# A change to a kernel

A Trainium2 kernel in raw Bass. Each change is traced through the code before it is run; then its result is given, and at the end why.

## The inputs

From the reference program:

~~~python
kernel_name = 'mk_early_fusion_d1_tok_img1024_r4_c33859'
~~~

The reference program's inputs, by name, type and shape:

~~~text
x: float32 [8, 64, 256, 4]
txt: float32 [8, 128, 256]
L0_tok_Wq_w: float32 [64, 64]
L0_tok_Wq_b: float32 [64]
L0_tok_Wk_w: float32 [64, 64]
L0_tok_Wk_b: float32 [64]
L0_tok_Wv_w: float32 [64, 64]
L0_tok_Wv_b: float32 [64]
L0_tok_w_bias: float32 [256, 256]
L0_tok_out_w: float32 [256, 256]
L0_tok_out_b: float32 [256]
L0_tok_ln_g: float32 [256]
L0_tok_ln_b: float32 [256]
L0_tok_local_mask: bool [256, 256]
L0_attn_W_in: float32 [256, 1024]
L0_attn_conv_w: float32 [512, 4]
L0_attn_conv_b: float32 [512]
L0_attn_W_x: float32 [512, 48]
L0_attn_W_dt: float32 [16, 512]
L0_attn_b_dt: float32 [512]
L0_attn_A_log: float32 [512, 16]
L0_attn_D: float32 [512]
L0_attn_W_out: float32 [512, 256]
L0_attn_gamma: float32 [256]
L0_attn_beta: float32 [256]
L0_ffn_norm_w: float32 [256]
L0_ffn_w_macro: float32 [4, 256]
L0_ffn_w_micro: float32 [4, 2, 256]
L0_ffn_w1: float32 [8, 512, 256]
L0_ffn_w2: float32 [8, 256, 512]
~~~

## The kernel

This version passes the check below. Parts that the changes do not touch are left out, as marked.

~~~python
from contextlib import ExitStack
import concourse.bass as bass
from concourse import mybir
F32 = mybir.dt.float32
BF16 = mybir.dt.bfloat16
F16 = mybir.dt.float16
I32 = mybir.dt.int32
ACT = mybir.ActivationFunctionType
ALU = mybir.AluOpType
AX = mybir.AxisListType.X
P = 128
B, F, L, H = 8, 64, 256, 4
LT = 128
D = H * F
T = L + LT
TB = T // P
LB = L // P
KB = D // P
DIN = 2 * D
M = DIN // P
S = 16
R = D // 16
TAPS = 4
G, EPG = 4, 2
E = G * EPG
FF = 512
FB = FF // P
LOOPS = 2
NX = LOOPS * E
LOG = G + E
W_TOP = 2.0 ** 14
LN_EPS, RMS_EPS, TOP_EPS = 1e-5, 1e-6, 1e-9
ROWS = ("out_b", "ln_g", "ln_b", "gamma", "beta")
C_CONV, C_CONVB, C_BDT, C_D, C_A = 0, TAPS, TAPS + 1, TAPS + 2, TAPS + 3
CH = TAPS + 3 + S
BESIDE = [
# ... lines 37 to 44 left out
BETWEEN = 6
RING = 4
HALVES = 2
HM = M // HALVES
ON_POOL = tuple(range(S))
def schedule(mamba, experts):
    beside = [(at, name, k) for at, name, k in BESIDE if mamba]
    steps = [("load", 0)] if mamba else []
    def piece(name):
        return [(name, BETWEEN)] if mamba else []
    if not experts:
        order = [(name, k) for _, name, k in beside]
        for before, maxima in (("mix", 2), ("mix_out", 3), ("widen_x", 3)):
            for _ in range(maxima):
                order.insert(order.index((before, 0)), ("w1_max", sum(name == "w1_max" for name, _ in order)))
        order.insert(order.index(("widen_x", 0)), ("w1_scale", 0))
        at = order.index(("widen_z", 0)) + 1
        order[at:at] = [("widen_z", m) for m in range(1, M)]
        for e in range(E):
            order.insert(order.index(("decay", 2 * e)) + 1, ("w1_split", e))
        steps += order
    else:
        steps += [("logits", 0), ("shift", 0)] + [beside.pop(0)[1:] for _ in range(2 * mamba)]
        units = [("weigh", 0)]
        for n in range(1, NX + 1):
            ups = [("up", n, 0), ("up", n, 1)] if n < NX else []
            downs = [("down", n - 1, 0), ("down", n - 1, 1)]
            if n == E:
                gate = [("widen_z", m) for m in range(1, M)] if mamba else []
                units += downs + piece("scan_in") + [("square", 1)] + gate[:2] + [("route", 1)] + piece("scan_run")
                units += [("low", 1)] + gate[2:] + piece("scan_out") + ups[:1] + [("logits", 1), ("shift", 1)] + ups[1:]
                units += [("weigh", 1)]
            elif n == 3:
                units += ups + downs
            else:
                for j in range(2):
                    units += ups[j:j + 1] + downs[j:j + 1]
        units.append(("store", 0))
        done = 0
        for unit in units:
            while unit[0] in ("up", "down") and beside and beside[0][0] <= done:
                steps.append(beside.pop(0)[1:])
            steps.append(unit)
            done += unit[0] in ("up", "down")
        steps += [one[1:] for one in beside]
    steps = [one if len(one) == 2 else (one[0], one[1:]) for one in steps]
    if mamba:
        steps += [("up", (NX, 0)), ("up", (NX, 1)), ("handover", 0)]
    placed = []
    for name, k in steps:
        placed.append((name, k))
        if name == "scan" and (k != BETWEEN or not experts):
            placed += [("scan_in", k), ("scan_run", k), ("scan_out", k)]
            if k < S - 1:
                placed.append(("sum_y", k))
        if name == "scan_out":
            placed.append(("sum_y", k))
    return placed
def fusion_kernel(nc, x, txt, w_qkv, w_bias_t, mask_t, out_w, rows, w_in, chan, w_x, w_dt, w_out,
                  w_route, norm_w, w1, w2, ident, pick, lower, rows_c, out):
    with ExitStack() as ctx:
        def sb(name, shape, dt=F32):
            return ctx.enter_context(nc.sbuf_tensor(name, shape, dt))
        def pb(name, shape):
            return ctx.enter_context(nc.psum_tensor(name, shape, F32))
        sems = {}
        def sem(name):
            sems[name] = ctx.enter_context(nc.semaphore(name))
            return sems[name]
        W1 = sb("W1", [P, 2, E, KB, FF], F16)
        W2 = sb("W2", [P, E, FB, D])
        WIN = sb("WIN", [P, KB, 2 * DIN])
        WX = sb("WX", [P, M, P])
        WDT = sb("WDT", [R, DIN])
        WOUT = sb("WOUT", [P, M, D])
        OW = sb("OW", [P, KB, D])
        WQ = sb("WQ", [F + 1, 4 * F])
        EWT = sb("EWT", [P, LB, L])
        ROW = sb("ROW", [P, len(ROWS), D])
        CHAN = sb("CHAN", [P, M, CH])
        WRF = sb("WRF", [P, KB, LOG])
        WR = sb("WR", [P, 2, KB, LOG], F16)
        NW = sb("NW", [P, KB])
        WMAX = sb("WMAX", [P, E + 1, KB])
        TOPW = sb("TOPW", [P, 4])
        WSCALE = sb("WSCALE", [P, KB])
        UNSCALE = sb("UNSCALE", [P, 1])
        IDENT = sb("IDENT", [P, P])
        PICKF = sb("PICKF", [P, 2 * S])
        PICK = sb("PICK", [P, 2 * S], BF16)
        LOWER = sb("LOWER", [P, TB, G * G])
        HALF = sb("HALF", [P, TB])
        X = sb("X", [F + 1, H, L])
        YTT = sb("YTT", [P, KB, L])
# ... lines 139 to 141 left out
        STAT = sb("STAT", [P, TB, 6])
        MV = sb("MV", [P, TB, 2])
        VE = sb("VE", [P, TB])
        RSTD = sb("RSTD", [P, TB])
        U = sb("U", [P, M, T])
        SZ = sb("SZ", [P, M, T])
        DT = sb("DT", [64, T])
        BC3 = sb("BC3", [P, T], BF16)
        DEL = sb("DEL", [P, M, T])
        DU = sb("DU", [P, M, T])
        Y = sb("Y", [P, M, T])
        DA = sb("DA", [P, 2, M, T])
        CB = sb("CB", [P, RING, T])
        HS = sb("HS", [P, M, T])
        HC = sb("HC", [P, 2, M, T])
        XB, EX, CONV = DU, HS, HS
        OPE, LNO = HC[:, 0], HC[:, 1]
        scratch = HC[:, :, :, :].rearrange("p a m t -> p (a m t)")
        EK = scratch[:, 0:1024].rearrange("p (b n) -> p b n", b=LB)
        SG = scratch[:, 1024:1536].rearrange("p (b n) -> p b n", b=LB)
        RES = scratch[:, 1536:2048].rearrange("p (b n) -> p b n", b=LB)
        YT = scratch[:, 2048:2560].rearrange("p (b n) -> p b n", b=LB)
        DD = scratch[:, 2560:3072].rearrange("p (b n) -> p b n", b=LB)
        REST = scratch[:, 2048:2048 + T]
        HI = scratch[:, 2560:2560 + T // 2].bitcast(BF16)
        MASK = scratch[:, 0:LB * L].bitcast(I32).rearrange("p (b n) -> p b n", b=LB)
        H2 = sb("H2", [P, TB, D])
        Z = sb("Z", [P, TB, D])
        ZN = sb("ZN", [P, TB, D])
        OUT = scratch[:, 0:TB * D].rearrange("p (b n) -> p b n", b=TB)
        ZNT = sb("ZNT", [P, LOOPS, 2, KB, T], F16)
        HH = sb("HH", [P, 2, FB, T])
        STAGE = HH[:, :, :, :].rearrange("p a f t -> p (a f t)").rearrange("p (s k n) -> p s k n", s=3, k=KB)
        SS = sb("SS", [P, TB])
        SSE = sb("SSE", [P, TB])
        RMS = sb("RMS", [P, TB])
        LG = sb("LG", [P, TB, LOG])
        PR = sb("PR", [P, TB, LOG])
        MX = sb("MX", [P, TB, 1 + G])
        SM = sb("SM", [P, TB, 1 + G])
        RK = sb("RK", [P, 2, TB, G * G])
        RANK = sb("RANK", [P, TB, G])
        TOP = sb("TOP", [P, 5, TB, G])
        TS = sb("TS", [P, 2, TB])
        YS = sb("YS", [P, TB, D])
        COMB = sb("COMB", [P, LOOPS, TB, E])
        HP = pb("HP", [P, 2, 512])
        YP = pb("YP", [P, 2, 512])
        MP = pb("MP", [P, 4, 512])
        DB = MP[:, 0:2, :].rearrange("p b n -> p (b n)")[:, 0:HM * T]
        def states(k):
            return (HS[:, :, :], HC[:, 0], HC[:, 1])[k % 3]
        def y_out(tb):
            return YP[:, tb // 2, (tb % 2) * D:(tb % 2 + 1) * D]
        BANKS = (3, 0, 1, 3)
        GATE_BANK = (MP[:, 1, 0:T], HP[:, 0, 0:T], HP[:, 1, 0:T], YP[:, 0, 0:T])
        ZTP = (MP[:, 2:4], HP)
        LGP = YP[:, 1, D:D + TB * LOG]
        weights_in = ctx.enter_context(nc.semaphore("weights_in"))
        early_in = ctx.enter_context(nc.semaphore("early_in"))
        prepared_late = ctx.enter_context(nc.semaphore("prepared_late"))
        w2_in = ctx.enter_context(nc.semaphore("w2_in"))
        v_prep = ctx.enter_context(nc.semaphore("v_prep"))
        prepared = ctx.enter_context(nc.semaphore("prepared"))
        prep_chain = ctx.enter_context(nc.semaphore("prep_chain"))
        arrived = ctx.enter_context(nc.semaphore("arrived"))
        go = ctx.enter_context(nc.semaphore("go"))
        sp_seen = ctx.enter_context(nc.semaphore("sp_seen"))
        x_in = sem("x_in")
        txt_in = sem("txt_in")
        v_chain = sem("v_chain")
# ... lines 213 to 260 left out
        ms_made = [sem(f"ms_made{j}") for j in range(LOOPS)]
        rms_made = [sem(f"rms_made{j}") for j in range(LOOPS)]
        zn_made = [sem(f"zn_made{j}") for j in range(LOOPS)]
        zn_turned = [sem(f"zn_turned{j}") for j in range(LOOPS)]
        znt_high = [sem(f"znt_high{j}") for j in range(LOOPS)]
        znt_low = [sem(f"znt_low{j}") for j in range(LOOPS)]
        logits_done = [sem(f"logits_done{j}") for j in range(LOOPS)]
        lg_shifted = [sem(f"lg_shifted{j}") for j in range(LOOPS)]
        lg_exped = [sem(f"lg_exped{j}") for j in range(LOOPS)]
        weighed = [sem(f"weighed{j}") for j in range(LOOPS)]
        squares = sem("squares")
        z_made = sem("z_made")
        w1_in = [sem(f"w1_in{j}") for j in range(3)]
        w1_maxed = sem("w1_maxed")
        top_in, top_out = sem("top_in"), sem("top_out")
        w1_scaled = sem("w1_scaled")
        w1_timed = sem("w1_timed")
        w1_high, w1_low = sem("w1_high"), sem("w1_low")
        hidden = sem("hidden")
        silued = sem("silued")
        y_done = sem("y_done")
        y_scaled = sem("y_scaled")
        y_added = sem("y_added")
        out_made = sem("out_made")
        stored = sem("stored")
        first, last = min(s.num for s in sems.values()), max(s.num for s in sems.values())
        assert last - first + 1 == len(sems)
        def run(eng, emit, meet):
            emit(eng, 0, True, False)
            meet(eng, 0)
            with eng.Fori(1, B) as i:
                emit(eng, i, True, True)
                meet(eng, i)
            emit(eng, B, False, True)
        def meet(eng, i):
            eng.drain().then_inc(arrived, 1)
            eng.wait_ge(go, i + 1)
        EARLY = [(EWT[:, :, :], w_bias_t), (X[0:F, :, :], x[0]), (WQ[:, :], w_qkv), (ROW[:, :, :], rows)]
        LATER = [(IDENT[:, :], ident), (OW[:, :, :], out_w), (WIN[:, :, :], w_in), (CHAN[:, :, :], chan),
                 (WX[:, :, :], w_x), (WDT[:, :], w_dt), (PICKF[:, :], pick), (WRF[:, :, :], w_route),
                 (NW[:, :], norm_w), (WOUT[:, :, :], w_out), (LOWER[:, :, :], lower)]
        def weights_ready(eng):
            eng.wait_ge(weights_in, 16 * len(LATER))
        block = ctx.enter_context(nc.Block())
        @block.sync
        def _(sp):
# ... lines 307 to 311 left out
            def emit(eng, i, mamba, experts):
                for stage, _k in schedule(mamba, experts):
                    if stage == "load":
                        ti = txt[i] if isinstance(i, int) else txt[bass.ds(i, 1), :, :].rearrange("a t d -> (a t) d")
                        eng.dma_start(H1[:, LB, :], ti).then_inc(txt_in, 16)
                    if stage == "turn_mixed":
                        eng.wait_ge(proj_done, LB)
                        xi = x[i + 1] if isinstance(i, int) else \
                            x[bass.ds(i + 1, 1), :, :, :].rearrange("a c h l -> (a c) h l")
                        eng.dma_start(X[0:F, :, :], xi).then_inc(x_in, 16)
                    if stage in ("w1_max", "w1_split"):
                        n = _k + (E if stage == "w1_split" else 0)
                        if 3 <= n < E + 3:
                            eng.wait_ge(w1_maxed, n - 2)
# ... lines 326 to 332 left out
                    if stage == "delta":
                        for n in range(RING):
                            eng.dma_start(CB[:, n, :], rows_c[S + n:S + n + 1, :].to_broadcast([P, T])).then_inc(c_in[n], 16)
                    if stage == "scan" and 1 <= _k <= S - RING:
                        n = _k + RING - 1
                        eng.wait_ge(hc_made, _k)
                        eng.dma_start(CB[:, n % RING, :], rows_c[S + n:S + n + 1, :].to_broadcast([P, T]))\
                            .then_inc(c_in[n % RING], 16)
                    if stage == "mamba_out" and not experts:
                        eng.dma_start(W2[:, :, :, :], w2).then_inc(w2_in, 16)
                        eng.wait_ge(w2_in, 16)
                    if stage == "handover":
                        eng.wait_ge(x_in, 16)
                    if stage == "store":
                        eng.wait_ge(out_made, 1)
                        if isinstance(i, int):
                            oi = out[i - 1].rearrange("(b p) d -> p b d", p=P)
                        else:
                            oi = out[bass.ds(i - 1, 1), :, :].rearrange("a (b p) d -> p (a b) d", p=P)
                        eng.dma_start(oi, OUT[:, :, :]).then_inc(stored, 16)
                        eng.wait_ge(stored, 16)
            def meet_sp(eng, i):
                turn = i + 1 if isinstance(i, int) else eng.snap(i + 1)
                eng.sem_inc(arrived, 1)
                eng.wait_ge(go, turn)
                eng.sem_inc(sp_seen, 1)
            run(sp, emit, meet_sp)
        @block.tensor
        def _(pe):
            pe.wait_ge(prepared, 2)
            def stay_warm(bank, n):
                for _ in range(n):
                    nc.tensor.matmul(bank, W1[:, 0, 0, 0, 0:P], ZNT[:, 0, 0, 0, :], start=True, stop=True)
            pe.wait_ge(early_in, 16 * (len(EARLY) + 1))
            def emit(pe, i, mamba, experts):
                ahead = 1 if experts else NX
                def mix_matmul(out_, lhsT, rhs, k, n):
                    return nc.tensor.matmul(out_, lhsT, rhs, start=(k == 0), stop=(k == n - 1))
                def second_layer(n, half):
                    if n:
                        pe.wait_ge(silued, FB * (n + 1 - ahead))
                    if n % E:
                        pe.wait_ge(y_scaled, TB * (n - 1 - n // E) + min(2 * half + 2, TB))
                    if n == E:
                        pe.wait_ge(y_added, TB * n)
                        if mamba:
                            pe.wait_ge(sz_made, M)
                    if n % E == 0 and half:
                        pe.wait_ge(lg_shifted[n // E], 2)
                    for tb in range(2 * half, min(2 * half + 2, TB)):
                        for fb in range(FB):
                            mm = mix_matmul(y_out(tb), HH[:, n % 2, fb, tb * P:(tb + 1) * P], W2[:, n % E, fb, :], fb, FB)
                    mm.then_inc(y_done, 1)
                for stage, k in schedule(mamba, experts):
                    if stage == "project":
                        for h in range(H):
                            mm = mix_matmul(MP[:, 2 * k + h // 2, (h % 2) * D:(h % 2 + 1) * D],
                                            X[:, h, k * P:(k + 1) * P], WQ[:, :], 0, 1)
                        mm.then_inc(proj_done, 1)
                    elif stage == "mix":
                        pe.wait_ge(kv_made, LB)
                        pe.wait_ge(res_made, LB)
                        pe.wait_ge(q_exped, LB)
                        for tb in range(LB):
                            for s in range(LB):
                                mm = mix_matmul(MP[:, tb, :], EWT[:, s, tb * P:(tb + 1) * P], EK[:, s, :], s, LB)
# ... lines 399 to 439 left out
                    elif stage == "widen_z":
                        if k == 0:
                            pe.wait_ge(xb_made, 3)
                        elif experts and k < 3:
                            pe.wait_ge(silued, FB * (E - ahead))
                        elif experts:
                            pe.wait_ge(y_added, TB * E)
                        for kb in range(KB):
                            mm = mix_matmul(GATE_BANK[k], WIN[:, kb, (M + k) * P:(M + k + 1) * P], X2T[:, kb, :], kb, KB)
# ... lines 449 to 467 left out
                    elif stage == "route":
                        if k:
                            pe.wait_ge(silued, FB * (E - ahead))
                            if mamba:
                                pe.wait_ge(sz_made, 3)
                            else:
                                stay_warm(HP[:, 0, 0:T], 20)
                        for tb in range(TB):
# ... lines 476 to 480 left out
                        if k and not mamba:
                            pe.wait_ge(y_added, TB * E)
                            stay_warm(YP[:, 0, 0:T], 12)
                    elif stage == "logits":
                        if k:
                            pe.wait_ge(y_added, TB * E)
                            pe.wait_ge(znt_low[k], 1)
                        for tb in range(TB):
# ... lines 489 to 493 left out
                        mm.then_inc(logits_done[k], 1)
                    elif stage == "up":
                        n, half = k
                        if half == 0 and n % E == 0:
                            pe.wait_ge(znt_low[n // E % LOOPS], 1)
                        for fb in (2 * half, 2 * half + 1):
                            before = FB * (n - ahead) + fb - 2
                            if before >= 0 and (n % E or half):
                                pe.wait_ge(silued, before + 1)
                            for kb in range(KB):
# ... lines 504 to 506 left out
                            mm.then_inc(hidden, 1)
                    elif stage == "down":
                        second_layer(*k)
            def meet_pe(pe, i):
                pe.drain().then_inc(arrived, 1)
                stay_warm(MP[:, 3, 0:T], 13)
                pe.wait_ge(go, i + 1)
            run(pe, emit, meet_pe)
        @block.scalar
        def _(act):
# ... lines 517 to 519 left out
            def prepare_late():
                act.wait_ge(weights_in, 16 * len(LATER))
                nc.scalar.activation(CHAN[:, :, C_A:], CHAN[:, :, C_A:], ACT.Exp).then_inc(prep_chain, 1)
                act.wait_ge(prep_chain, 2)
                nc.scalar.mul(CHAN[:, :, C_A:], CHAN[:, :, C_A:], -1.0).then_inc(prepared_late, 1)
                weights_ready(act)
            def emit(act, i, mamba, experts):
                ahead = 1 if experts else NX
                for stage, k in schedule(mamba, experts):
                    if stage == "project":
# ... lines 530 to 533 left out
                        nc.scalar.activation(SG[:, k, :].rearrange("p (h n) -> p h n", h=H), pj[:, :, 0:F],
                                             ACT.Exp, scale=-1.0).then_inc(q_exped, 1)
                    elif stage == "turn_mixed":
                        if not experts:
                            prepare_late()
                        act.wait_ge(yt_turned, 1)
                        nc.scalar.activation(YTT[:, :, :].rearrange("p k t -> p (k t)"), MP[:, 2, :],
                                             ACT.Copy).then_inc(ytt_copied, 1)
                    elif stage == "turn_x2":
                        act.wait_ge(x2_turned, 1)
                        nc.scalar.activation(X2T[:, :, :], MP[:, 0:KB, 0:T], ACT.Copy).then_inc(x2t_copied, 1)
                    elif stage == "widen_x":
                        act.wait_ge(widened, k + 1)
                        nc.scalar.activation(CONV[:, k, :], MP[:, (k + 2) % 4, 0:T], ACT.Identity,
                                             bias=CHAN[:, k, C_CONVB:C_CONVB + 1],
                                             scale=CHAN[:, k, TAPS - 1:TAPS]).then_inc(tap_made, 1)
                    elif stage == "u":
                        act.wait_ge(conv_done, k + 1)
# ... lines 552 to 555 left out
                    elif stage == "states_in":
                        act.wait_ge(dbc_done, 1)
                        nc.scalar.activation(DT[:, :], MP[0:64, 2, 0:T], ACT.Copy).then_inc(dt_copied, 1)
                    elif stage == "delta":
                        for m in range(M):
# ... lines 561 to 565 left out
                        act.wait_ge(abs_made, M)
                        nc.scalar.activation(EX[:, :, :], EX[:, :, :], ACT.Exp, scale=-1.0).then_inc(ex_made, 1)
                    elif stage == "ln":
                        act.wait_ge(ope_made, 1)
                        nc.scalar.activation(LNO, OPE, ACT.Ln).then_inc(ln_made, 1)
                    elif stage == "decay":
                        if k == 0:
                            act.wait_ge(del_made, 1)
                            if not experts:
                                act.wait_ge(prepared_late, 2)
                        for kk in (k, k + 1):
                            if kk >= 2:
                                act.wait_ge(scanned, HALVES * (kk - 1))
                            for m in range(M):
                                ins = nc.scalar.activation(DA[:, kk % 2, m, 1:], DEL[:, m, 1:], ACT.Exp,
                                                           scale=CHAN[:, m, C_A + kk:C_A + kk + 1])
                            ins.then_inc(da_made, 1)
                    elif stage == "square" and k:
                        for tb in range(TB):
                            act.wait_ge(y_added, TB * (E - 1) + tb + 1)
                            nc.scalar.activation(ZN[:, tb, :], Z[:, tb, :], ACT.Square,
                                                 accum_out=SS[:, tb:tb + 1]).then_inc(squares, 1)
                    elif stage == "low":
                        act.wait_ge(zn_turned[k], 1)
                        nc.scalar.activation(ZNT[:, k, 0], ZTP[k][:, :, 0:T], ACT.Copy).then_inc(znt_high[k], 1)
                    elif stage == "shift":
                        act.wait_ge(lg_shifted[k], 2)
                        nc.scalar.activation(PR[:, :, :], LG[:, :, :], ACT.Exp).then_inc(lg_exped[k], 1)
                    elif stage == "down" and k[0] % E < E - 1:
                        n, half = k
                        for tb in range(2 * half, min(2 * half + 2, TB)):
                            act.wait_ge(y_done, 2 * n + half + 1)
                            if n:
                                act.wait_ge(y_added, TB * (n - 1) + tb + 1)
                            if n % E == 0 and tb == 0:
                                act.wait_ge(weighed[n // E], 1)
                            nc.scalar.activation(YS[:, tb, :], y_out(tb), ACT.Copy,
                                                 scale=COMB[:, n // E, tb, n % E:n % E + 1]).then_inc(y_scaled, 1)
                    elif stage == "up":
                        n, half = k
                        if half == 0:
                            if experts and n >= 2:
                                act.wait_ge(y_done, 2 * (n - 1))
                            if not experts:
                                act.wait_ge(w1_low, E)
                        for fb in (2 * half, 2 * half + 1):
                            act.wait_ge(hidden, FB * (n - ahead) + fb + 1)
                            nc.scalar.activation(HH[:, n % 2, fb, :], HP[:, fb % 2, 0:T], ACT.Silu,
                                                 scale=UNSCALE[:, 0:1]).then_inc(silued, 1)
                    elif stage == "w1_split":
                        act.wait_ge(w1_scaled, 1)
                        act.wait_ge(w1_in[(E + k) % 3], 16 * ((E + k) // 3 + 1))
                        slot = STAGE[:, (E + k) % 3]
                        for kb in range(KB):
                            nc.scalar.activation(slot[:, kb, :], slot[:, kb, :], ACT.Copy,
                                                 scale=WSCALE[:, kb:kb + 1]).then_inc(w1_timed, 1)
                        act.wait_ge(w1_timed, KB * (k + 1))
                        nc.scalar.activation(W1[:, 0, k], slot, ACT.Copy).then_inc(w1_high, 1)
                    elif stage == "handover":
                        act.wait_ge(z_made, 1)
                        if experts:
                            act.wait_ge(out_made, 1)
                        nc.scalar.activation(H2[:, :, :], H1[:, :, :], ACT.Copy).then_inc(h2_copied, 1)
            run(act, emit, meet)
        @block.vector
        def _(dve):
# ... lines 632 to 641 left out
            def emit(dve, i, mamba, experts):
                count = [0]
                def link(ins):
                    count[0] += 1
                    ins.then_inc(v_chain, 1)
                    dve.wait_ge(v_chain, count[0])
                def variance(src, var):
                    for tb in range(TB if src is not None else 0):
                        ins = v.bn_stats(STAT[:, tb, :], src[:, tb, :])
                        if tb < TB - 1:
                            ins.then_inc(v_chain, 1)
                            count[0] += 1
                    link(ins)
                    for tb in range(TB):
                        ins = v.bn_aggr(MV[:, tb, :], STAT[:, tb, :])
                        if tb < TB - 1:
                            ins.then_inc(v_chain, 1)
                            count[0] += 1
                    link(ins)
                    v.tensor_scalar(VE[:, :], MV[:, :, 1], LN_EPS, None, ALU.add).then_inc(var, 1)
                def normalise(dst, src, blocks, rstd):
                    dve.wait_ge(rstd, 1)
                    for tb in range(blocks):
                        ins = v.tensor_scalar(dst[:, tb, :], src[:, tb, :], MV[:, tb, 0:1], RSTD[:, tb:tb + 1],
                                              ALU.subtract, ALU.mult)
                        if tb < blocks - 1:
                            ins.then_inc(v_chain, 1)
                            count[0] += 1
                    return ins
                def add_expert(n, half):
                    for tb in range(2 * half, min(2 * half + 2, TB)):
                        dve.wait_ge(y_done, 2 * n + half + 1)
                        dve.wait_ge(y_added, TB * n)
                        v.scalar_tensor_tensor(out=Z[:, tb, :], in0=y_out(tb), scalar=COMB[:, n // E, tb, n % E:n % E + 1],
                                               in1=Z[:, tb, :], op0=ALU.mult, op1=ALU.add).then_inc(y_added, 1)
                def wide(ap):
                    return ap.rearrange("p m t -> p (m t)")
                def into_states(k, half):
                    n = HALVES * k + half
                    if n:
                        dve.wait_ge(scanned, n)
                    own = slice(HM * half, HM * (half + 1))
                    v.tensor_tensor(DB.rearrange("p (m t) -> p m t", m=HM), DU[:, own, :],
                                    MP[:, 2 + k % 2, 0:T].unsqueeze(1).to_broadcast([P, HM, T]), ALU.mult).then_inc(db_made, 1)
                for stage, k in schedule(mamba, experts):
                    if stage == "project":
                        pj = MP[:, 2 * k:2 * k + 2, :].rearrange("p b (h n) -> p (b h) n", n=D)
                        dve.wait_ge(k_exped, k + 1)
                        dve.wait_ge(q_exped, k + 1)
                        v.tensor_tensor(EK[:, k, 0:D].rearrange("p (h n) -> p h n", h=H),
                                        EK[:, k, D:].rearrange("p (h n) -> p h n", h=H),
                                        pj[:, :, 2 * F:3 * F], ALU.mult).then_inc(kv_made, 1)
                        v.tensor_tensor(RES[:, k, :].rearrange("p (h n) -> p h n", h=H),
                                        ROW[:, 0, :].rearrange("p (h n) -> p h n", h=H),
                                        pj[:, :, 3 * F:4 * F], ALU.add).then_inc(res_made, 1)
                    elif stage == "mix":
                        dve.wait_ge(q_exped, LB)
                        dve.wait_ge(mixed, LB)
                        link(v.scalar_tensor_tensor(out=DD[:, :, :], in0=SG[:, :, :], scalar=1.0,
                                                    in1=MP[:, 0:LB, D:], op0=ALU.add, op1=ALU.mult))
                        link(v.reciprocal(DD[:, :, :], DD[:, :, :]))
                        v.tensor_tensor(YT[:, :, :], DD[:, :, :], MP[:, 0:LB, 0:D], ALU.mult).then_inc(yt_made, 1)
                    elif stage == "turn_mixed" and not experts:
                        dve.wait_ge(weights_in, 16 * len(LATER))
                        v.tensor_copy(PICK[:, :], PICKF[:, :]).then_inc(prepared_late, 1)
                        weights_ready(dve)
                    elif stage == "mix_out":
                        dve.wait_ge(out_projected, 1)
                        dve.wait_ge(res_made, LB)
                        link(v.tensor_tensor(H1[:, 0:LB, :], RES[:, :, :],
                                             MP[:, 3, :].rearrange("p (b n) -> p b n", b=LB), ALU.add))
                        dve.wait_ge(txt_in, 16)
                        variance(H1, var1)
# ... lines 715 to 718 left out
                    elif stage == "widen_x":
                        dve.wait_ge(tap_made, k + 1)
                        xin = MP[:, (k + 2) % 4, 0:T]
                        for j in range(1, TAPS):
                            ins = v.scalar_tensor_tensor(out=CONV[:, k, j:], in0=xin[:, 0:T - j],
                                                         scalar=CHAN[:, k, TAPS - 1 - j:TAPS - j],
                                                         in1=CONV[:, k, j:], op0=ALU.mult, op1=ALU.add)
                            if j < TAPS - 1:
                                link(ins)
                            else:
                                ins.then_inc(conv_done, 1)
                    elif stage == "states_in":
# ... lines 731 to 744 left out
                    elif stage == "delta":
                        for m in range(M):
                            dve.wait_ge(abs_made, m + 1)
                            v.tensor_scalar(XB[:, m, :], MP[:, BANKS[m], 0:T], CHAN[:, m, C_BDT:C_BDT + 1], None,
                                            ALU.add).then_inc(xb_made, 1)
                        dve.wait_ge(xb_made, M)
                        dve.wait_ge(ex_made, 1)
                        v.tensor_scalar(OPE, EX[:, :, :], 1.0, None, ALU.add).then_inc(ope_made, 1)
                        dve.wait_ge(ope_made, 1)
                        link(v.scalar_tensor_tensor(out=wide(EX[:, :, :]), in0=wide(OPE), scalar=-1.0, in1=wide(EX[:, :, :]),
                                                    op0=ALU.add, op1=ALU.subtract))
                        link(v.scalar_tensor_tensor(out=wide(EX[:, :, :]), in0=wide(XB[:, :, :]), scalar=0.0,
                                                    in1=wide(EX[:, :, :]), op0=ALU.max, op1=ALU.subtract))
                        dve.wait_ge(ln_made, 1)
                        v.tensor_tensor(DEL[:, :, :], LNO, EX[:, :, :], ALU.add).then_inc(del_made, 1)
                        dve.wait_ge(del_made, 1)
                        dve.wait_ge(u_made, M)
# ... lines 762 to 767 left out
                    elif stage == "scan_run":
                        dve.wait_ge(da_made, k + 1)
                        if k >= 3:
                            dve.wait_ge(y_summed, k - 2)
                        for half in range(HALVES):
                            if half:
                                into_states(k, half)
                            dve.wait_ge(db_made, HALVES * k + half + 1)
                            own = slice(HM * half, HM * (half + 1))
                            v.tensor_tensor_scan(wide(states(k)[:, own, :]), wide(DA[:, k % 2, own]), DB, 0.0,
                                                 ALU.mult, ALU.add).then_inc(scanned, 1)
                    elif stage == "scan_out" and k not in ON_POOL:
                        dve.wait_ge(c_in[k % RING], 16 * (k // RING + 1))
                        dve.wait_ge(scanned, HALVES * (k + 1))
# ... lines 782 to 785 left out
                    elif stage == "mamba_out":
# ... lines 787 to 806 left out
                        link(v.tensor_tensor(SSE[:, :], SSE[:, :], RSTD[:, :], ALU.mult))
                        v.tensor_scalar(SSE[:, :], SSE[:, :], RMS_EPS, None, ALU.add).then_inc(ms_made[0], 1)
                        normalise(X2, H1, TB, rstd4).then_inc(z_made, 1)
                        dve.wait_ge(z_made, 1)
# ... lines 811 to 859 left out
                    elif stage == "weigh":
                        dve.wait_ge(lg_exped[k], 1)
                        macro = PR[:, :, 0:G]
                        micro = PR[:, :, G:].rearrange("p b (g e) -> p b g e", e=EPG)
                        link(v.tensor_reduce(SM[:, :, 0], macro, AX, ALU.add))
                        link(v.tensor_reduce(SM[:, :, 1:], micro, AX, ALU.add))
                        link(v.reciprocal(SM[:, :, :], SM[:, :, :]))
                        link(v.tensor_tensor(macro, macro, SM[:, :, 0:1].to_broadcast([P, TB, G]), ALU.mult))
# ... lines 868 to 875 left out
                        link(v.tensor_tensor(RK[:, 1], RK[:, 1], LOWER[:, :, :], ALU.mult))
                        link(v.tensor_tensor(RK[:, 0], RK[:, 0], RK[:, 1], ALU.add))
                        link(v.tensor_reduce(RANK[:, :, :], gt, AX, ALU.add))
                        kept, lead, share, second, weight = (TOP[:, j] for j in range(5))
                        link(v.scalar_tensor_tensor(out=kept, in0=RANK[:, :, :], scalar=1.5, in1=macro,
                                                    op0=ALU.is_lt, op1=ALU.mult))
                        link(v.tensor_reduce(TS[:, 0], kept, AX, ALU.add))
                        link(v.tensor_scalar(TS[:, 0], TS[:, 0], TOP_EPS, None, ALU.add))
                        link(v.reciprocal(TS[:, 1], TS[:, 0]))
                        link(v.tensor_tensor(kept, kept, TS[:, 1].unsqueeze(2).to_broadcast([P, TB, G]), ALU.mult))
                        link(v.tensor_tensor(lead, micro[:, :, :, 0], micro[:, :, :, 1], ALU.max))
                        link(v.tensor_scalar(share, lead, TOP_EPS, None, ALU.add))
                        link(v.reciprocal(share, share))
                        link(v.tensor_tensor(lead, lead, share, ALU.mult))
                        link(v.tensor_tensor(weight, lead, kept, ALU.mult))
                        link(v.tensor_tensor(second, micro[:, :, :, 1], micro[:, :, :, 0], ALU.is_gt))
                        comb = COMB[:, k].rearrange("p b (g e) -> p b g e", e=EPG)
                        link(v.tensor_tensor(comb[:, :, :, 1], second, weight, ALU.mult))
                        v.tensor_tensor(comb[:, :, :, 0], weight, comb[:, :, :, 1], ALU.subtract).then_inc(weighed[k], 1)
                    elif stage == "down" and k[0] % E == E - 1:
                        add_expert(*k)
                    elif stage == "store":
                        dve.wait_ge(y_added, TB * NX)
                        v.tensor_tensor(OUT[:, :, :], H2[:, :, :], Z[:, :, :], ALU.add).then_inc(out_made, 1)
                    elif stage == "handover":
                        if experts:
# ... lines 902 to 905 left out
        def _(pool):
            pool.wait_ge(prepared, 2)
            pool.wait_ge(early_in, 16 * (len(EARLY) + 1))
            def emit(pool, i, mamba, experts):
                g = nc.gpsimd
                def power(dst, src, var, rstd, n):
                    pool.wait_ge(var, n)
                    g.tensor_tensor(dst, src, HALF[:, :], ALU.pow).then_inc(rstd, 1)
                for stage, k in schedule(mamba, experts):
                    if stage == "turn_mixed" and not experts:
                        weights_ready(pool)
                    elif stage == "mix_out":
                        power(RSTD[:, :], VE[:, :], var1, rstd1, 1)
                        pool.wait_ge(h1_scaled, 1)
                        g.tensor_tensor(H1[:, 0:LB, :], X2[:, 0:LB, :], ROW[:, 1:2, :].to_broadcast([P, LB, D]),
                                        ALU.mult).then_inc(g_chain, 1)
                        pool.wait_ge(g_chain, 1)
                        g.tensor_tensor(H1[:, 0:LB, :], H1[:, 0:LB, :], ROW[:, 2:3, :].to_broadcast([P, LB, D]),
                                        ALU.add).then_inc(h1_made, 1)
                        power(RSTD[:, :], VE[:, :], var2, rstd2, 1)
                    elif stage == "states_in":
                        pool.wait_ge(u_made, M)
                        for m in range(M):
                            g.tensor_scalar(Y[:, m, :], U[:, m, :], CHAN[:, m, C_D:C_D + 1], None, ALU.mult)\
                                .then_inc(y_started, 1)
                        pool.wait_ge(y_started, M)
                    elif stage == "scan_out" and k in ON_POOL:
                        pool.wait_ge(scanned, HALVES * (k + 1))
                        pool.wait_ge(c_in[k % RING], 16 * (k // RING + 1))
                        if k:
                            pool.wait_ge(hc_made, k)
                        g.tensor_tensor(states(k), states(k), CB[:, k % RING, :].unsqueeze(1).to_broadcast([P, M, T]), ALU.mult)\
                            .then_inc(hc_made, 1)
                    elif stage == "sum_y":
                        pool.wait_ge(hc_made, k + 1)
                        if k:
                            pool.wait_ge(y_summed, k)
                        g.tensor_tensor(Y[:, :, :], Y[:, :, :], states(k), ALU.add).then_inc(y_summed, 1)
                    elif stage == "power3":
                        power(RSTD[:, :], VE[:, :], var3, rstd3, 1)
                    elif stage == "power4":
                        power(RSTD[:, :], VE[:, :], var4, rstd4, 1)
                    elif stage == "down" and k[0] % E < E - 1:
                        n, half = k
                        for tb in range(2 * half, min(2 * half + 2, TB)):
                            pool.wait_ge(y_scaled, TB * (n - n // E) + tb + 1)
                            if n:
                                pool.wait_ge(y_added, TB * (n - 1) + tb + 1)
                            g.tensor_tensor(Z[:, tb, :], Z[:, tb, :], YS[:, tb, :], ALU.add).then_inc(y_added, 1)
                    elif stage == "power_z" or (stage == "route" and k):
                        power(RMS[:, :], SSE[:, :], ms_made[k], rms_made[k], 1)
                    elif stage == "w1_scale":
                        pool.wait_ge(top_in, 1)
                        g.partition_all_reduce(TOPW[:, 1:2], TOPW[:, 0:1], P, bass.bass_isa.ReduceOp.max)\
                            .then_inc(top_out, 1)
                    elif stage == "w1_split":
                        pool.wait_ge(w1_high, k + 1)
                        g.tensor_tensor(W1[:, 1, k], STAGE[:, (E + k) % 3], W1[:, 0, k], ALU.subtract).then_inc(w1_low, 1)
            def meet_pool(pool, i):
                pool.wait_ge(arrived, 4)
                pool.drain()
                pool.sem_clear(range(first, last + 1))
                pool.sem_clear(arrived)
                pool.sem_inc(go, 1)
            run(pool, emit, meet_pool)
def _blocks(a, p=P):
    import numpy as np
    return np.ascontiguousarray(np.moveaxis(a.reshape(-1, p, *a.shape[1:]), 0, 1))
def kernel(**inputs):
    import numpy as np
# ... lines 976 to 1023 left out
    args = [nc.dram_tensor(f"in_{k}", v.shape, mybir.dt.from_np(v.dtype), kind="ExternalInput").ap()
            for k, v in arrays.items()]
    args.append(nc.dram_tensor("rows_c", (2 * S, T), F32, kind="Internal").ap())
    args.append(nc.dram_tensor("out_h", (B, T, D), F32, kind="ExternalOutput").ap())
# ... lines 1028 to 1031 left out
~~~

## The check

Each version is built for the chip and then run in the instruction-level simulator with its race detector on. The run must end, and the outputs must be finite and agree with the reference within bounds. A version can fail by a data race, a semaphore race, a deadlock, NaN or inf, wrong values, a read of memory that it has not written, or a refusal by the build. The simulator fills memory that was never written with NaN and refuses most reads of bytes that still belong to an earlier tile.

## Change 1, to the kernel above

~~~diff
--- before.py
+++ after.py
@@ -183,7 +183,6 @@
         RANK = sb("RANK", [P, TB, G])
         TOP = sb("TOP", [P, 5, TB, G])
         TS = sb("TS", [P, 2, TB])
-        YS = sb("YS", [P, TB, D])
         COMB = sb("COMB", [P, LOOPS, TB, E])
         HP = pb("HP", [P, 2, 512])
         YP = pb("YP", [P, 2, 512])
@@ -279,7 +278,6 @@
         hidden = sem("hidden")
         silued = sem("silued")
         y_done = sem("y_done")
-        y_scaled = sem("y_scaled")
         y_added = sem("y_added")
         out_made = sem("out_made")
         stored = sem("stored")
@@ -371,10 +369,9 @@
                 def second_layer(n, half):
                     if n:
                         pe.wait_ge(silued, FB * (n + 1 - ahead))
-                    if n % E:
-                        pe.wait_ge(y_scaled, TB * (n - 1 - n // E) + min(2 * half + 2, TB))
+                    if n:
+                        pe.wait_ge(y_added, TB * (n - 1) + min(2 * half + 2, TB))
                     if n == E:
-                        pe.wait_ge(y_added, TB * n)
                         if mamba:
                             pe.wait_ge(sz_made, M)
                     if n % E == 0 and half:
@@ -591,16 +588,6 @@
                     elif stage == "shift":
                         act.wait_ge(lg_shifted[k], 2)
                         nc.scalar.activation(PR[:, :, :], LG[:, :, :], ACT.Exp).then_inc(lg_exped[k], 1)
-                    elif stage == "down" and k[0] % E < E - 1:
-                        n, half = k
-                        for tb in range(2 * half, min(2 * half + 2, TB)):
-                            act.wait_ge(y_done, 2 * n + half + 1)
-                            if n:
-                                act.wait_ge(y_added, TB * (n - 1) + tb + 1)
-                            if n % E == 0 and tb == 0:
-                                act.wait_ge(weighed[n // E], 1)
-                            nc.scalar.activation(YS[:, tb, :], y_out(tb), ACT.Copy,
-                                                 scale=COMB[:, n // E, tb, n % E:n % E + 1]).then_inc(y_scaled, 1)
                     elif stage == "up":
                         n, half = k
                         if half == 0:
@@ -669,6 +656,8 @@
                             count[0] += 1
                     return ins
                 def add_expert(n, half):
+                    if n % E == 0:
+                        dve.wait_ge(weighed[n // E], 1)
                     for tb in range(2 * half, min(2 * half + 2, TB)):
                         dve.wait_ge(y_done, 2 * n + half + 1)
                         dve.wait_ge(y_added, TB * n)
@@ -683,7 +672,12 @@
                     own = slice(HM * half, HM * (half + 1))
                     v.tensor_tensor(DB.rearrange("p (m t) -> p m t", m=HM), DU[:, own, :],
                                     MP[:, 2 + k % 2, 0:T].unsqueeze(1).to_broadcast([P, HM, T]), ALU.mult).then_inc(db_made, 1)
+                finished = []
                 for stage, k in schedule(mamba, experts):
+                    if stage in ("up", "down"):
+                        for n, half in finished:
+                            add_expert(n, half)
+                        finished = [k] if stage == "down" and k[0] % E < E - 1 else []
                     if stage == "project":
                         pj = MP[:, 2 * k:2 * k + 2, :].rearrange("p b (h n) -> p (b h) n", n=D)
                         dve.wait_ge(k_exped, k + 1)
@@ -945,13 +939,6 @@
                         power(RSTD[:, :], VE[:, :], var3, rstd3, 1)
                     elif stage == "power4":
                         power(RSTD[:, :], VE[:, :], var4, rstd4, 1)
-                    elif stage == "down" and k[0] % E < E - 1:
-                        n, half = k
-                        for tb in range(2 * half, min(2 * half + 2, TB)):
-                            pool.wait_ge(y_scaled, TB * (n - n // E) + tb + 1)
-                            if n:
-                                pool.wait_ge(y_added, TB * (n - 1) + tb + 1)
-                            g.tensor_tensor(Z[:, tb, :], Z[:, tb, :], YS[:, tb, :], ALU.add).then_inc(y_added, 1)
                     elif stage == "power_z" or (stage == "route" and k):
                         power(RMS[:, :], SSE[:, :], ms_made[k], rms_made[k], 1)
                     elif stage == "w1_scale":
~~~

### Trace

1. Hunks in order.
 - `YS` (SBUF, 3 x 256 fp32 per partition) goes.
 - Semaphore `y_scaled` goes.
 - PE `second_layer`: the `y_scaled` wait becomes `y_added >= TB * (n - 1) + min(2 * half + 2, TB)` for every n > 0, and the extra `TB * n` wait at n == E goes.
 - ACT: the "down" branch goes. It waited on `y_done`, `y_added` and `weighed`, read YP and COMB, wrote YS and incremented `y_scaled`.
 - DVE `add_expert`: a wait on `weighed[n // E]` is added when n % E == 0.
 - DVE loop: a `finished` list defers `add_expert` to the next "up" or "down" stage.
 - Pool: the "down" branch goes. It waited on `y_scaled` and `y_added`, read YS, updated Z and incremented `y_added`.

2. Removed names. Does a printed line still use `YS` or `y_scaled`? Their printed uses were the ACT branch, the Pool branch and the PE wait, and all three are gone. The assert `last - first + 1 == len(sems)` counts a sem list that shrinks by one, and the neighbours `y_done` and `y_added` are still allocated in a row. SBUF use falls by 3072 bytes per partition.

3. Is every expert added exactly once? Early part: up(1,0), down(0,0) sets `finished=[(0,0)]`; up(1,1) adds (0,0) and clears the list; down(0,1) sets [(0,1)]; up(2,0) adds it. At n == 3 the order is up(3,0), up(3,1), down(2,0), down(2,1): down(2,1) first adds (2,0), then stores (2,1), and up(4,0) adds that. Around the loop boundary: down(6,1) is stored, and down(7,0) adds (6,1) before the branch `add_expert(*k)` adds (7,0). Since 7 % 8 == E - 1, nothing is stored. End: down(14,1) is flushed at down(15,0), and (15,0) and (15,1) are added directly. Nothing is pending at "store". In the mamba-only round only up(NX, ·) occurs, and the list is empty. Total increments are 16 x 3 = 48, equal to `TB * NX`.

4. `y_added` values. Expert n raises it from 3n to 3n+3 in the order tb 0, 1, 2, all from DVE. `dve.wait_ge(y_added, TB * n)` before each add means n=1 waits 3, n=8 waits 24 and n=15 waits 45. The read of `Z[:, tb, :]` written by expert n-1 is therefore behind a completion, not just behind issue order. The tb 0 and tb 1 adds of one half touch different Z blocks. With n=0 the wait is 0. The initial Z comes from a writer in a left-out part; every printed experts stage follows the barrier of the preceding round, where PE, ACT and DVE drain before `arrived`.

5. COMB. Expert 0 reads COMB[:, 0] and expert 8 reads COMB[:, 1]. The last "weigh" instruction increments `weighed[k]` without a following `link`, so a same-engine read needs a wait: the Trainium skill's VectorE page says the DRAIN does not make same-engine read-after-write safe. `dve.wait_ge(weighed[n // E], 1)` supplies it for n = 0 and 8. Weigh(1) stands before up(9,0), while the (8,0) add comes at up(9,1), so the wait refers to an earlier instruction and cannot block for ever.

6. PSUM banks. `y_out(0)` and `y_out(1)` are in YP bank 0, `y_out(2)` in bank 1. Can PE overwrite while DVE reads? PE down(1,0) waits y_added >= 2, so both bank 0 reads of expert 0 are complete; down(1,1) waits >= 3, so the bank 1 read is complete. Middle: down(5,0) waits 14 and down(5,1) waits 15. At n=8: half 0 waits 23, half 1 waits 24. Expert 7's tb 2 read may be in bank 1 as far as the 23 alone goes, but half 0 writes bank 0. Besides, logits(1) earlier on PE already waited for 24. Last: down(15,1) waits 45. In the other direction, DVE waits `y_done >= 2 * n + half + 1`, which rides on the last matmul of that half, and matmuls complete in order.

7. Other users of YP. LGP is in bank 1: logits(1) waits 24, its DVE reader is gated by `lg_shifted[n // E]` before down(8,1), and the same gate with index 0 protects down(0,1). `GATE_BANK[3]` is bank 0: widen_z 3 waits `y_added, TB * E`, and the `sz_made, M` wait at n == E stays for down(8,0). The warm-up on `YP[:, 0, 0:T]` comes after 24 too. No bank is left to two engines.

8. Deadlock through deferral. Could PE wait for an add that DVE has placed behind work needing that PE step? PE at down(n,half) needs add (n-1,half). Add (n-1,0) is flushed no later than down(n-1,1), and add (n-1,1) no later than down(n,0), both before DVE passes down(n,half). Beside pieces between down and flush need no work that waits for the deferred add. ACT up(n+1,0) needs `y_done` 2n, meaning down(n-1,1), placed before it; at n+1 = 3 that is down(1,1), and it holds. PE up needs `silued` from earlier ups. No cycle is formed.

9. Waits lost on ACT. HH reuse: ACT up(n) waits `y_done, 2 * (n - 1)`, so up(2) waits 2 and reuses slot 0 after down(0). The wait is explicit. PR in shift(1) waits `lg_shifted[1], 2`, incremented by DVE after weigh(0). Square(1) reads Z after 22, 23 and 24. Expert 8 must not overwrite Z before square reads it: the add waits `weighed[1]`, reached through the squares, RMS, zn and logits chain. Parts of that chain are left out.

10. Waits lost on Pool. Pool used to order its earlier `sum_y` and `scan_out` work before DVE, since DVE's expert 15 waited for Pool's 45. That transitive order is now gone. Does DVE need it? OUT is `scratch[:, 0:768]`, over HC[:, 0], which states(1), (4), ... (13) use and Pool reads. DVE "store" waits only `y_added`, now DVE's own. `scan_run` k waits `y_summed, k - 2`: k=15 waits 13, leaving sum_y(13) on HC[:, 0] uncovered by that line alone. The "mamba_out" stage on DVE should consume Y, but its wait and the BESIDE positions are left out. If it stands before "store" and waits for the complete Y, the write is ordered. The printed lines show no breach, only a remaining risk.

11. Legality and values. The add reads one PSUM tensor, one SBUF tensor and a [P,1] SBUF scalar on VectorE, all at partition 0, and writes SBUF. This is an allowed combination with no quadrant mismatch. Product then sum in fp32 matches the former scale and add. GpSimd gets no PSUM operand.

12. Weighing. Counts, banks, RAW on Z and COMB, and progress all close on printed lines. The riskiest new access is DVE reading YP against PE rewriting it, closed by `pe.wait_ge(y_added, TB * (n - 1) + min(2 * half + 2, TB))`. The residual doubt is the Pool ordering before OUT in step 10, a possible data race resting on unseen lines. The forecast is that the version should pass.

Verdict before the run: it passes the check (chance of passing: 85 in 100).

### Result

The version passed the check. It also gave the right result on a Trainium2 chip.

## Why change 1 passed

A near version failed with a data race:

~~~text
RaceCondition: Single-core race (core 0)
READ(COMB) without proper synchronization with prior op WRITE(COMB) which is DVE instruction #2055, but this READ is only synchronized with DVE instructions through #2054.
Prior Instruction I-3728 : DVE TensorTensor wait:S[v_chain]>=25 out=[dt.float32@COMB_set:[[48, 128], [2, 12]]] in=[dt.float32@TOP_set+48:[[60, 128], [1, 12]], dt.float32@COMB_set+1:[[48, 128], [2, 12]]] op=AluOpType.subtract  update:S[weighed0]++1
[cut]
~~~

From that version to this one:

~~~diff
--- before.py
+++ after.py
@@ -657,4 +657,6 @@
                     return ins
                 def add_expert(n, half):
+                    if n % E == 0:
+                        dve.wait_ge(weighed[n // E], 1)
                     for tb in range(2 * half, min(2 * half + 2, TB)):
                         dve.wait_ge(y_done, 2 * n + half + 1)
~~~

The weakest place is the first read of `COMB` by `add_expert`. The last "weigh" instruction writes `comb[:, :, :, 0]` and ends in `.then_inc(weighed[k], 1)` with no `link`, so `v_chain` does not cover it. Before the change, `act.wait_ge(weighed[n // E], 1)` guarded the first `COMB` read of each loop, on ACT. Change 1 removes that branch and moves the read to DVE, the writer's own engine. For n = 0, `y_done >= 1` and `y_added >= 0` say nothing about `weighed[0]`.

The near version lacks `dve.wait_ge(weighed[n // E], 1)`. The message names the prior write as the DVE subtract that updates `weighed0`, instruction #2055, with the read synchronised only through #2054. The reader is not named; likely it is the add of expert 0, tb 0. With the wait, experts 0 and 8 start after the write, and later experts follow through `y_added`.

The deciding rule is that DVE issue order does not make a same-engine read-after-write safe. The message applies it, and the Trainium skill's VectorE page says the same of silicon: a `[P,1]` scalar operand can be read stale. The near version on a chip: not run. This version ran correctly there.

The trace in hindsight. The forecast was right. Step 5 decided it: it notes that the last "weigh" write has no `link` and names the added wait for n = 0 and 8, which is exactly the near version's fault. Recounted: 16 x 3 = 48 increments; PE waits of 2 and 3 at n = 1, 14 and 15 at n = 5, 23 and 24 at n = 8, and 45 for down(15,1). Step 12 ranks the YP rewrite as the riskiest access, though the near run shows the COMB read to be the fragile one. Steps 4, 9 and 10 lean on left-out lines. The pass settles, for the checker, the step 10 doubt about Pool work before the write of `OUT`.

To carry over. When a consumer moves onto the DVE that also produces its operand, check that the wait removed from the old engine reappears before the first read, especially where the producer's last instruction signals a different semaphore from the chain.
